# Conditioned residual stack: LSTM, convolution with state-space scan, LoRA, gated recurrence

A Trainium2 kernel in raw Bass, and a series of changes to it. Each change is traced through the code, then its result is given.

The sequence of 512 steps is cut into 32 chunks of 16 steps, and each engine runs a software pipeline over chunks: the LSTM works on chunk c, the convolution, scan and LoRA layers on chunk c - 1, and the gated recurrence of layer 3 trails by a further chunk and `LAG` steps. fp32 operands are split into bf16 high and low halves; the tensor engine forms the products in eight PSUM banks, the scalar engine does the activations, the vector engine the sums and splits, and gpsimd the low halves and the layer-3 leak and output. The 64 convolution taps of a chunk are spread over eight steps as filler on the vector engine. Each engine has its own instruction stream, and cumulative semaphores, one for each kind of result, order every exchange between them. Input and output chunks move by DMA from the sync queue.

## The inputs

The reference program's inputs, by name, type and shape:

~~~text
x: float32 [16, 512, 512]
cond_1024: float32 [16, 512]
L0_cond_Wx: float32 [512, 2048]
L0_cond_Wh: float32 [512, 2048]
L0_cond_b: float32 [2048]
L1_cond_conv_b: float32 [512]
L1_cond_Wp: float32 [512, 128]
L1_cond_bp: float32 [128]
L1_cond_Ws: float32 [512, 64]
L1_cond_bs: float32 [64]
L1_cond_A_log: float32 [64]
L1_cond_dt_log: float32 [64]
L1_cond_Wo: float32 [64, 512]
L1_cond_bo: float32 [512]
L2_cond_base_layer: float32 [512, 512]
L2_cond_w1: float32 [512, 512]
L2_cond_b1: float32 [512]
L2_cond_w2: float32 [512, 8192]
L2_cond_b2: float32 [8192]
L2_cond_ln_g: float32 [512]
L2_cond_ln_b: float32 [512]
L3_cond_W: float32 [512, 1024]
L3_cond_b: float32 [512]
L3_cond_alpha: float32 [512]
~~~

## The kernel

This version passes the check below.

~~~python
import concourse.bass as bass
from concourse import mybir
from contextlib import ExitStack
B = 16
T = 512
D = 512
P = 128
KT = D // P
S = 16
C = S * B
NCH = T // S
NG = 4 * D // P
NGIF = 3 * D // P
GIF = NGIF * B
W1 = KT * B
N = 64
TAPS = 16
R = 8
LAG = 4
EPS = 1e-5
PIECE = 4096
HALO = (TAPS - 1) * B
SMALL = {}
_at = 0
for _name, _n in (("cond", W1), ("b0", NG), ("conv_b", KT), ("bo", KT), ("b3", KT), ("b1", KT), ("ln_g", KT),
                  ("ln_b", KT), ("b2", 2 * KT * R), ("alpha", W1), ("bp", 1), ("bs", 1), ("a_dt", 2),
                  ("mask", C), ("ident", P)):
    SMALL[_name] = slice(_at, _at + _n)
    _at += _n
NSMALL = _at
DVE_VAR, DVE_NORM = 3, 5
DVE_AE = DVE_NORM + KT
DVE_LORA = 26
SETUP_DVE = DVE_LORA + 3 * KT + KT + 2
PE_HIDDEN = 2
CONV_OPS = TAPS * KT
CONV_PER = 9
SCAN_OPS = 9
XW_FIRST = 3
XW_COUNT = {3: 2, 4: 1, 5: 2, 6: 2, 7: 2, 8: 2, 9: 1, 10: 2, 11: 1, 12: 1}
XW_AT, _at = [], 0
for _s in range(S):
    XW_AT.append(range(_at, _at + XW_COUNT.get(_s, 0)))
    _at += XW_COUNT.get(_s, 0)
assert _at == NG
def lora_read(t):
    return DVE_LORA + (3 * t if t < KT else 2 * KT + t) + 1
N_PIECES = 7 + 2 * KT
def cond_resid_kernel(nc, xT, cond_row, small, pieces, outT):
    f32 = mybir.dt.float32
    bf16 = mybir.dt.bfloat16
    ALU = mybir.AluOpType
    ACT = mybir.ActivationFunctionType
    ctx = ExitStack()
    with ctx:
        def sb(name, cols, dt=f32, parts=P):
            return ctx.enter_context(nc.sbuf_tensor(name, [parts, cols], dt))
        def sem(name):
            return ctx.enter_context(nc.semaphore(name))
        wh = [sb(f"wh_{p}", KT * 4 * D, bf16) for p in ("hi", "lo")]
        wx = [sb(f"wx_{p}", KT * 4 * D, bf16) for p in ("hi", "lo")]
        m1 = [sb(f"base_wz_{p}", 2 * KT * D, bf16) for p in ("hi", "lo")]
        m2 = [sb(f"wg_wp_ws_wo_{p}", PIECE, bf16) for p in ("hi", "lo")]
        lra = [sb(f"lora_a_{p}", KT * P, bf16) for p in ("hi", "lo")]
        lrb = [sb(f"lora_b_{p}", D, bf16) for p in ("hi", "lo")]
        def whs(p, kt, ft):
            return wh[p][:, (kt * NG + ft) * P:(kt * NG + ft + 1) * P]
        def wxs(p, kt, ft):
            return wx[p][:, (kt * NG + ft) * P:(kt * NG + ft + 1) * P]
        def bases(p, kt, ot):
            return m1[p][:, kt * D + ot * P:kt * D + (ot + 1) * P]
        def wzs(p, kt, ot):
            return m1[p][:, (KT + kt) * D + ot * P:(KT + kt) * D + (ot + 1) * P]
        def wgs(p, kt, ot):
            return m2[p][:, kt * D + ot * P:kt * D + (ot + 1) * P]
        def wps(p, kt):
            return m2[p][:, KT * D + kt * P:KT * D + (kt + 1) * P]
        def wss(p, kt):
            return m2[p][:, KT * D + D + kt * P:KT * D + D + (kt + 1) * P]
        def wos(p, ot):
            return m2[p][0:N, KT * D + 2 * D + ot * P:KT * D + 2 * D + (ot + 1) * P]
        sp = sb("small_params", NSMALL)
        def par(name, k=None):
            a = SMALL[name]
            return sp[:, a] if k is None else sp[:, a.start + k:a.start + k + 1]
        leak = sb("leak", W1)
        ssm = sb("ssm_params", 8, parts=N)
        decay_t = sb("decay_tile", C, parts=N)
        xw = sb("xw", 2 * S * NG * B)
        x_in = sb("x_in", KT * C)
        x_s = [sb(f"x_{p}", KT * C, bf16) for p in ("hi", "lo")]
        x_res = sb("x_res", KT * C)
        x1 = sb("x1", KT * C)
        win = sb("win", KT * (HALO + C))
        conv = sb("conv", KT * C)
        conv_s = [sb(f"conv_{p}", KT * C, bf16) for p in ("hi", "lo")]
        win_s = conv_s
        x2, x2_s = conv, conv_s
        x3 = sb("x3", KT * C)
        x3_s = [sb(f"x3_{p}", KT * C, bf16) for p in ("hi", "lo")]
        zw = sb("zw", KT * C)
        z_c = sb("z_cur", S * W1)
        zw_c = sb("zw_cur", S * W1)
        outb = sb("outb", KT * C)
        gsum = sb("gate_sums", NG * B)
        fi = sb("sig_f_i", 2 * W1)
        cg = sb("c_and_g", 2 * W1)
        fcig = sb("fc_ig", 2 * W1)
        so = sb("sig_o", W1)
        tc = sb("tanh_c", W1)
        h0 = sb("h0", W1)
        h0_s = sb("h0_split", 2 * W1, bf16)
        s3 = sb("l3_sums", W1)
        gate3 = sb("l3_gate", W1)
        gz = sb("l3_gz", W1)
        hl = sb("l3_h_leak", W1)
        pre3 = sb("l3_pre", W1)
        h3 = sb("l3_h", W1)
        h3_s = sb("l3_h_split", 2 * W1, bf16)
        spa = sb("sp_terms", C, parts=N)
        spe = spl = spa
        spr = sb("sp_relu", C, parts=N)
        bt = sb("b_t", C, parts=N)
        ct = sb("c_t", C, parts=N)
        bu = sb("b_u", C, parts=N)
        vbt = sb("v_bt", C, parts=N)
        state = sb("state", C, parts=N)
        y = sb("y", C, parts=N)
        y_s = [sb(f"y_{p}", C, bf16, parts=N) for p in ("hi", "lo")]
        vm = sb("lora_v", C)
        v_s = [sb(f"lora_v_{p}", C, bf16) for p in ("hi", "lo")]
        crow = outb[0:B, 0:D]
        stats = sb("ln_stats", 16, parts=B)
        ae = x1
        hid = x2
        lrt = x3
        def pb(name):
            return ctx.enter_context(nc.psum_tensor(name, [P, 512], f32))
        p_gif, p_o, p_l3, p_x0, p_x1, p_m0, p_m1, p_p = (
            pb(n) for n in ("p_gif", "p_o", "p_l3", "p_x0", "p_x1", "p_m0", "p_m1", "p_proj"))
        p_x = [p_x0, p_x1]
        p_m = [p_m0, p_m1]
        small_in, piece_in = sem("small_in"), [sem("piece_in_even"), sem("piece_in_odd")]
        piece_split = sem("piece_split")
        x_loaded, res_loaded, out_stored = sem("x_loaded"), sem("res_loaded"), sem("out_stored")
        setup_dve, setup_act, setup_pe = sem("setup_dve"), sem("setup_act"), sem("setup_pe")
        x_split_hi, x_split_lo = sem("x_split_hi"), sem("x_split_lo")
        xw_mm, xw_done = sem("xw_mm"), sem("xw_done")
        gif_mm, o_mm = sem("gif_mm"), sem("o_mm")
        gif_part, gif_sum, o_part, o_sum = sem("gif_part"), sem("gif_sum"), sem("o_part"), sem("o_sum")
        g_tanh, fi_sig, o_sig, c_tanh = sem("g_tanh"), sem("fi_sig"), sem("o_sig"), sem("c_tanh")
        fcig_done, c_new, h0_f32, h0_split, x1_done = (sem(n) for n in ("fcig_done", "c_new", "h0_f32", "h0_split", "x1_done"))
        win_moved, win_hi, win_lo, u_mm, conv_op, conv_hi, conv_lo, proj_mm = (
            sem(n) for n in ("win_moved", "win_hi", "win_lo", "u_mm", "conv_op", "conv_hi", "conv_lo", "proj_mm"))
        sp_abs, c_done, sp_exp, sp_log, scan_op, wo_mm, x2_done, x2_hi, x2_lo = (
            sem(n) for n in ("sp_abs_done", "c_done", "sp_exp_done", "sp_log_done", "scan_op", "wo_mm", "x2_done",
                             "x2_hi_done", "x2_lo_done"))
        v_mm, v_op, l2_mm, x3_done, x3_hi, x3_lo, zw_mm, zw_done, z_moved = (
            sem(n) for n in ("v_mm", "v_op", "l2_mm", "x3_done", "x3_hi_done", "x3_lo_done", "zw_mm", "zw_done", "z_moved"))
        l3_mm, s3_part, s3_sum, l3_gate, l3_gz, l3_pre, l3_h, l3_split, l3_leak, l3_out = (
            sem(n) for n in ("l3_mm", "s3_part", "s3_sum", "l3_gate_done", "l3_gz_done", "l3_pre_done", "l3_h_done",
                             "l3_split", "l3_leak_done", "l3_out_done"))
        def kb(t, lo, n=W1):
            return t[:, lo:lo + n].rearrange("p (k b) -> p k b", b=B)
        def step_cols(t, s):
            return t[:, :].rearrange("p (k c) -> p k c", k=KT)[:, :, s * B:(s + 1) * B]
        def tile(t, k):
            return t[:, k * C:(k + 1) * C]
        def xw_slots(p):
            return xw[:, bass.ds(p * (S * NG * B), S * NG * B)].rearrange("p (t g) -> p t g", t=S)
        def xw_step(p, s):
            return xw[:, bass.ds(p * (S * NG * B) + s * NG * B, NG * B)].rearrange("p (g b) -> p g b", b=B)
        win_v = win[:, :].rearrange("p (k c) -> p k c", k=KT)
        x1_v = x1[:, :].rearrange("p (k c) -> p k c", k=KT)
        h0_v = h0_s[:, :].rearrange("p (k q b) -> p k q b", q=2, b=B)
        h3_v = h3_s[:, :].rearrange("p (k q b) -> p k q b", q=2, b=B)
        block = ctx.enter_context(nc.Block())
        def has_l0(c):
            return not isinstance(c, int) or c < NCH
        def has_mid(c):
            return not isinstance(c, int) or 1 <= c <= NCH
        def has_z(c):
            return not isinstance(c, int) or 2 <= c <= NCH + 1
        def has_l3(c, s):
            return not isinstance(c, int) or 0 <= S * (c - 2) + s - LAG < T
        def iterations(engine, body):
            for c in (0, 1, 2):
                body(c)
            with engine.Fori(3, NCH) as c:
                body(c)
            for c in (NCH, NCH + 1, NCH + 2):
                body(c)
        @block.sync
        def _(sync):
            sync.dma_start(sp[:, :], small).then_inc(small_in, 16)
            sync.dma_start(crow, cond_row).then_inc(small_in, 16)
            sync.dma_start(x_in[:, :], xT[0, :, :]).then_inc(x_loaded, 16)
            for n in range(N_PIECES):
                if 2 <= n < 8:
                    sync.wait_ge(piece_split, n - 1)
                elif n >= 8:
                    sync.wait_ge(setup_pe, PE_HIDDEN + n - 8)
                sync.dma_start(xw[:, (n % 2) * PIECE:(n % 2 + 1) * PIECE], pieces[n, :, :]).then_inc(piece_in[n % 2], 16)
            def body(c):
                if has_l0(c):
                    sync.wait_ge(x_split_hi, c + 1)
                    sync.wait_ge(x_split_lo, c + 1)
                    sync.dma_start(x_in[:, :], xT[c + 1, :, :]).then_inc(x_loaded, 16)
                    if not (isinstance(c, int) and c == 0):
                        sync.wait_ge(x1_done, S * c)
                    sync.dma_start(x_res[:, :], xT[c, :, :]).then_inc(res_loaded, 16)
                if not isinstance(c, int) or c >= 3:
                    sync.wait_ge(l3_out, S * (c - 2))
                    sync.dma_start(outT[c - 3, :, :], outb[:, :]).then_inc(out_stored, 16)
            iterations(sync, body)
            sync.wait_ge(out_stored, 16 * NCH)
            sync.wait_ge(x_loaded, 16 * (NCH + 1))
        @block.gpsimd
        def _(pool):
            def low(dst, src, hi, done, ready, n):
                pool.wait_ge(ready, n)
                nc.gpsimd.tensor_tensor(dst, src, hi, ALU.subtract).then_inc(done, 1)
            low(x_s[1][:, :], x_in[:, :], x_s[0][:, :], x_split_lo, x_split_hi, 1)
            def body(c):
                m = c - 1
                for s in range(S):
                    g3 = S * (c - 2) + s - LAG
                    if s == 0 and has_l0(c):
                        low(x_s[1][:, :], x_in[:, :], x_s[0][:, :], x_split_lo, x_split_hi, c + 2)
                    if s == 0 and has_z(c):
                        low(x3_s[1][:, :], x3[:, :], x3_s[0][:, :], x3_lo, x3_hi, c - 1)
                    if s == 1 and has_mid(c):
                        pool.wait_ge(win_hi, c)
                        nc.gpsimd.tensor_tensor(win_s[1][:, :].rearrange("p (k c) -> p k c", k=KT), win_v[:, :, HALO:],
                                                win_s[0][:, :].rearrange("p (k c) -> p k c", k=KT),
                                                ALU.subtract).then_inc(win_lo, 1)
                    if s == 8 and has_mid(c):
                        low(conv_s[1][:, :], conv[:, :], conv_s[0][:, :], conv_lo, conv_hi, c)
                    if s == 12 and has_mid(c):
                        low(x2_s[1][:, :], x2[:, :], x2_s[0][:, :], x2_lo, x2_hi, c)
                    if has_l3(c, s):
                        if not (isinstance(c, int) and c == 2 and s == LAG):
                            pool.wait_ge(l3_h, g3)
                            pool.wait_ge(l3_pre, g3)
                        else:
                            pool.wait_ge(setup_dve, SETUP_DVE)
                        nc.gpsimd.tensor_tensor(hl[:, :], h3[:, :], leak[:, :], ALU.mult).then_inc(l3_leak, 1)
                        if s == LAG and not (isinstance(c, int) and c == 2):
                            pool.wait_ge(out_stored, 16 * (c - 2))
                        pool.wait_ge(l3_h, g3 + 1)
                        t = (s - LAG) % S
                        nc.gpsimd.tensor_tensor(step_cols(outb, t), kb(z_c, t * W1), kb(h3, 0), ALU.add).then_inc(l3_out, 1)
            iterations(pool, body)
        SETUP_ACT = {}
        @block.scalar
        def _(act):
            done = [0]
            def setup(name, ins):
                ins.then_inc(setup_act, 1)
                done[0] += 1
                SETUP_ACT[name] = done[0]
            act.wait_ge(small_in, 32)
            setup("abs", nc.scalar.activation(ssm[:, 3:5], par("a_dt")[0:N, :], ACT.Abs))
            act.wait_ge(setup_act, 1)
            setup("exp", nc.scalar.activation(ssm[:, 5:7], ssm[:, 3:5], ACT.Exp, scale=-1.0))
            act.wait_ge(setup_act, 2)
            setup("log", nc.scalar.activation(ssm[:, 3:5], ssm[:, 5:7], ACT.Ln, bias=1.0))
            act.wait_ge(setup_dve, DVE_VAR)
            setup("std", nc.scalar.activation(stats[:, 9:10], stats[:, 8:9], ACT.Sqrt))
            act.wait_ge(setup_pe, 2)
            for it in range(KT):
                setup("gelu", nc.scalar.activation(hid[:, it * B:(it + 1) * B], p_p[:, 64 + it * B:64 + (it + 1) * B],
                                                   ACT.Gelu, bias=par("b1", it)))
            def high(dst, src, done, ready, n):
                act.wait_ge(ready, n)
                nc.scalar.activation(dst, src, ACT.Copy).then_inc(done, 1)
            def xw_out(q, par_, ft):
                act.wait_ge(xw_mm, NG * q + ft + 1)
                out = xw_slots(par_)[:, :, ft * B:(ft + 1) * B]
                nc.scalar.activation(out, p_x[ft % 2][:, 0:C].rearrange("p (t b) -> p t b", b=B), ACT.Identity,
                                     bias=par("b0", ft)).then_inc(xw_done, 1)
            high(x_s[0][:, :], x_in[:, :], x_split_hi, x_loaded, 16)
            act.wait_ge(setup_pe, PE_HIDDEN + 2 * KT)
            for ft in range(NG):
                xw_out(0, 0, ft)
            def body(c):
                for s in range(S):
                    g = S * c + s
                    g3 = S * (c - 2) + s - LAG
                    if s == 0 and has_l0(c):
                        act.wait_ge(xw_mm, NG * (c + 1))
                        high(x_s[0][:, :], x_in[:, :], x_split_hi, x_loaded, 16 * (c + 2))
                    if s == 0 and has_z(c):
                        high(x3_s[0][:, :], x3[:, :], x3_hi, x3_done, KT * (c - 1))
                    if has_l0(c):
                        act.wait_ge(gif_sum, g + 1)
                        nc.scalar.activation(cg[:, W1:2 * W1], gsum[:, 0:W1], ACT.Tanh).then_inc(g_tanh, 1)
                        nc.scalar.activation(fi[:, :], gsum[:, W1:3 * W1], ACT.Sigmoid).then_inc(fi_sig, 1)
                        act.wait_ge(o_sum, g + 1)
                        nc.scalar.activation(so[:, :], gsum[:, 3 * W1:4 * W1], ACT.Sigmoid).then_inc(o_sig, 1)
                        act.wait_ge(c_new, g + 1)
                        nc.scalar.activation(tc[:, :], cg[:, 0:W1], ACT.Tanh).then_inc(c_tanh, 1)
                    if has_l3(c, s):
                        act.wait_ge(s3_sum, g3 + 1)
                        nc.scalar.activation(gate3[:, :], s3[:, :], ACT.Sigmoid).then_inc(l3_gate, 1)
                        act.wait_ge(l3_pre, g3 + 1)
                        if not (isinstance(c, int) and c == 2 and s == LAG):
                            act.wait_ge(l3_split, 2 * g3 + 2)
                            act.wait_ge(l3_out, g3)
                        act.wait_ge(l3_leak, g3 + 1)
                        nc.scalar.activation(h3[:, :], pre3[:, :], ACT.Tanh).then_inc(l3_h, 1)
                    if s == 0 and has_mid(c):
                        act.wait_ge(win_moved, 2 * c)
                        nc.scalar.activation(win_s[0][:, :].rearrange("p (k c) -> p k c", k=KT), win_v[:, :, HALO:],
                                             ACT.Copy).then_inc(win_hi, 1)
                    if s == 7 and has_mid(c):
                        high(conv_s[0][:, :], conv[:, :], conv_hi, conv_op, CONV_OPS * c)
                    if s == 9 and has_mid(c):
                        act.wait_ge(proj_mm, c)
                        nc.scalar.activation(spa[:, :], p_p[0:N, 0:C], ACT.Abs, bias=par("bp")[0:N, :]).then_inc(sp_abs, 1)
                        nc.scalar.activation(ct[:, :], p_p[N:P, 0:C], ACT.Tanh, bias=par("bp")[N:P, :]).then_inc(c_done, 1)
                        act.wait_ge(sp_abs, c)
                        nc.scalar.activation(spe[:, :], spa[:, :], ACT.Exp, scale=-1.0).then_inc(sp_exp, 1)
                        act.wait_ge(sp_exp, c)
                        nc.scalar.activation(spl[:, :], spe[:, :], ACT.Ln, bias=1.0).then_inc(sp_log, 1)
                    if s == 11 and has_mid(c):
                        high(x2_s[0][:, :], x2[:, :], x2_hi, x2_done, KT * c)
                    if s in (2, 3) and has_z(c):
                        for ot in (2 * (s - 2), 2 * (s - 2) + 1):
                            act.wait_ge(zw_mm, KT * (c - 2) + 2 * (s - 2) + 2)
                            nc.scalar.activation(tile(zw, ot), p_m[ot // 2][:, (ot % 2) * C:(ot % 2 + 1) * C], ACT.Identity,
                                                 bias=par("b3", ot)).then_inc(zw_done, 1)
                    if has_l0(c):
                        for ft in XW_AT[s]:
                            xw_out(c + 1, (c + 1) % 2, ft)
            iterations(act, body)
        @block.tensor
        def _(pe):
            mm = nc.tensor.matmul
            def three(out, ws, xs, kts, first, last):
                todo = [(k, a, b) for k in kts for a, b in ((0, 0), (0, 1), (1, 0))]
                ins = None
                for n, (k, a, b) in enumerate(todo):
                    ins = mm(out, ws(a, k), xs(b, k), start=first and n == 0, stop=last and n == len(todo) - 1)
                return ins
            pe.wait_ge(setup_dve, DVE_NORM)
            for k in range(KT):
                ins = nc.tensor.transpose(p_p[:, k * B:(k + 1) * B], outb[0:B, k * P:(k + 1) * P], par("ident")[0:B, 0:B])
            ins.then_inc(setup_pe, 1)
            pe.wait_ge(piece_in[0], 16 * 4)
            pe.wait_ge(setup_dve, DVE_AE)
            for it in range(KT):
                for k in range(KT):
                    ins = mm(p_p[:, 64 + it * B:64 + (it + 1) * B], xw[:, k * D + it * P:k * D + (it + 1) * P],
                             ae[:, k * B:(k + 1) * B], start=k == 0, stop=k == KT - 1)
            ins.then_inc(setup_pe, 1)
            pe.wait_ge(setup_act, SETUP_ACT["gelu"])
            for t in range(2 * KT):
                n = 7 + t
                pe.wait_ge(piece_in[n % 2], 16 * (n // 2 + 1))
                if t >= 2:
                    pe.wait_ge(setup_dve, lora_read(t - 2))
                for r in range(R):
                    for k in range(KT):
                        ins = mm(p_m[t % 2][:, r * B:(r + 1) * B],
                                 xw[:, (n % 2) * PIECE + (k * R + r) * P:(n % 2) * PIECE + (k * R + r + 1) * P],
                                 hid[:, k * B:(k + 1) * B], start=k == 0, stop=k == KT - 1)
                ins.then_inc(setup_pe, 1)
            pe.wait_ge(setup_dve, lora_read(2 * KT - 1))
            for t in range(KT):
                ins = nc.tensor.transpose(p_p[:, t * P:(t + 1) * P], lrt[:, t * P:(t + 1) * P], par("ident"))
            ins.then_inc(setup_pe, 1)
            def xw_products(q, ft):
                if isinstance(q, int) and q == 0 and ft < 2:
                    pass
                else:
                    pe.wait_ge(xw_done, NG * q + ft - 1)
                three(p_x[ft % 2][:, 0:C], lambda a, k: wxs(a, k, ft), lambda b, k: tile(x_s[b], k), range(KT),
                      True, True).then_inc(xw_mm, 1)
            def lstm_products(c, s):
                pe.wait_ge(h0_split, 2 * (S * c + s) + 2)
                for ft in range(NG):
                    bank, at = (p_gif, ft) if ft < NGIF else (p_o, ft - NGIF)
                    for k in range(KT):
                        mm(bank[:, at * 2 * B:(at + 1) * 2 * B], whs(0, k, ft), h0_s[:, k * 2 * B:(k + 1) * 2 * B],
                           start=k == 0, stop=False)
                    for k in range(KT):
                        ins = mm(bank[:, at * 2 * B:at * 2 * B + B], whs(1, k, ft), h0_s[:, k * 2 * B:k * 2 * B + B],
                                 start=False, stop=k == KT - 1)
                    if ft == NGIF - 1:
                        ins.then_inc(gif_mm, 1)
                ins.then_inc(o_mm, 1)
            def l3_products(g3):
                pe.wait_ge(l3_split, 2 * g3 + 2)
                for ot in range(KT):
                    for k in range(KT):
                        mm(p_l3[:, ot * 2 * B:(ot + 1) * 2 * B], wgs(0, k, ot), h3_s[:, k * 2 * B:(k + 1) * 2 * B],
                           start=k == 0, stop=False)
                    for k in range(KT):
                        ins = mm(p_l3[:, ot * 2 * B:ot * 2 * B + B], wgs(1, k, ot), h3_s[:, k * 2 * B:k * 2 * B + B],
                                 start=False, stop=k == KT - 1)
                ins.then_inc(l3_mm, 1)
            pe.wait_ge(piece_split, 6)
            pe.wait_ge(setup_dve, SETUP_DVE)
            pe.wait_ge(x_split_hi, 1)
            pe.wait_ge(x_split_lo, 1)
            for ft in range(NG):
                xw_products(0, ft)
            def body(c):
                for s in range(S):
                    if has_l0(c):
                        lstm_products(c, s)
                    if s in (1, 2) and has_z(c):
                        if s == 1:
                            pe.wait_ge(x3_hi, c - 1)
                            pe.wait_ge(x3_lo, c - 1)
                        for ot in (2 * (s - 1), 2 * (s - 1) + 1):
                            three(p_m[ot // 2][:, (ot % 2) * C:(ot % 2 + 1) * C], lambda a, k: wzs(a, k, ot),
                                  lambda b, k: tile(x3_s[b], k), range(KT), True, True).then_inc(zw_mm, 1)
                    if s == 4 and has_mid(c):
                        pe.wait_ge(win_hi, c)
                        pe.wait_ge(win_lo, c)
                        three(p_p[:, C:2 * C], lambda a, k: wss(a, k), lambda b, k: tile(win_s[b], k), range(KT),
                              True, True).then_inc(u_mm, 1)
                    if s == 9 and has_mid(c):
                        pe.wait_ge(conv_hi, c)
                        pe.wait_ge(conv_lo, c)
                        three(p_p[:, 0:C], lambda a, k: wps(a, k), lambda b, k: tile(conv_s[b], k), range(KT),
                              True, True).then_inc(proj_mm, 1)
                    if s == 11 and has_mid(c):
                        pe.wait_ge(scan_op, SCAN_OPS * c)
                        for ot in range(KT):
                            three(p_m[ot // 2][:, (ot % 2) * C:(ot % 2 + 1) * C], lambda a, k: wos(a, ot),
                                  lambda b, k: y_s[b][:, :], (0,), True, True).then_inc(wo_mm, 1)
                    if s == 13 and has_mid(c):
                        pe.wait_ge(x2_hi, c)
                        pe.wait_ge(x2_lo, c)
                        three(p_p[:, 0:C], lambda a, k: lra[a][:, k * P:(k + 1) * P], lambda b, k: tile(x2_s[b], k),
                              range(KT), True, True).then_inc(v_mm, 1)
                    if s in (14, 15) and has_mid(c):
                        pe.wait_ge(v_op, 3 * c)
                        for ot in (2 * (s - 14), 2 * (s - 14) + 1):
                            out = p_m[ot // 2][:, (ot % 2) * C:(ot % 2 + 1) * C]
                            three(out, lambda a, k: bases(a, k, ot), lambda b, k: tile(x2_s[b], k), range(KT), True, False)
                            three(out, lambda a, k: lrb[a][:, ot * P:(ot + 1) * P], lambda b, k: v_s[b][:, :], (0,),
                                  False, True).then_inc(l2_mm, 1)
                    if has_l0(c) and XW_AT[s]:
                        if s == XW_FIRST:
                            pe.wait_ge(x_split_hi, c + 2)
                            pe.wait_ge(x_split_lo, c + 2)
                        for ft in XW_AT[s]:
                            xw_products(c + 1, ft)
                    if has_l3(c, s):
                        l3_products(S * (c - 2) + s - LAG)
            iterations(pe, body)
        @block.vector
        def _(dve):
            tt, ts, stt = nc.vector.tensor_tensor, nc.vector.tensor_scalar, nc.vector.scalar_tensor_tensor
            n_setup = [0]
            def setup(ins):
                ins.then_inc(setup_dve, 1)
                n_setup[0] += 1
            def settled():
                dve.wait_ge(setup_dve, n_setup[0])
            dve.wait_ge(small_in, 32)
            setup(nc.vector.bn_stats(stats[:, 0:6], crow))
            settled()
            setup(nc.vector.bn_aggr(stats[:, 6:8], stats[:, 0:6]))
            settled()
            setup(ts(stats[:, 8:9], stats[:, 7:8], EPS, None, ALU.add))
            assert n_setup[0] == DVE_VAR
            dve.wait_ge(setup_act, SETUP_ACT["std"])
            setup(nc.vector.reciprocal(stats[:, 10:11], stats[:, 9:10]))
            settled()
            setup(ts(crow, crow, stats[:, 6:7], stats[:, 10:11], ALU.subtract, ALU.mult))
            assert n_setup[0] == DVE_NORM
            dve.wait_ge(setup_pe, 1)
            for k in range(KT):
                setup(ts(ae[:, k * B:(k + 1) * B], p_p[:, k * B:(k + 1) * B], par("ln_g", k), par("ln_b", k),
                         ALU.mult, ALU.add))
            assert n_setup[0] == DVE_AE
            setup(stt(ssm[:, 0:2], par("a_dt")[0:N, :], 0.0, ssm[:, 3:5], ALU.max, ALU.add))
            settled()
            setup(tt(ssm[:, 2:3], ssm[:, 0:1], ssm[:, 1:2], ALU.mult))
            setup(nc.vector.memset(decay_t[:, :], 1.0))
            settled()
            setup(ts(ssm[:, 2:3], ssm[:, 2:3], -1.0, 1.0, ALU.mult, ALU.add))
            setup(nc.vector.memset(decay_t[:, :].rearrange("p (b t) -> p b t", t=S)[:, :, 0], 0.0))
            settled()
            setup(ts(decay_t[:, :], decay_t[:, :], ssm[:, 2:3], None, ALU.mult))
            setup(nc.vector.memset(cg[:, :], 0.0))
            setup(nc.vector.memset(win[:, :], 0.0))
            setup(nc.vector.memset(state[:, :], 0.0))
            setup(ts(leak[:, :], par("alpha"), -1.0, 1.0, ALU.mult, ALU.add))
            setup(nc.vector.tensor_copy(h3[:, :], par("cond")))
            for v, done in ((h0_v, h0_split), (h3_v, l3_split)):
                nc.vector.tensor_copy(v[:, :, 0, :], kb(par("cond"), 0)).then_inc(done, 1)
                dve.wait_ge(done, 1)
                tt(v[:, :, 1, :], kb(par("cond"), 0), v[:, :, 0, :], ALU.subtract).then_inc(done, 1)
            places = [(wh, 0), (wh, PIECE), (wx, 0), (wx, PIECE), (m1, 0), (m2, 0)]
            for n, (dst, at) in enumerate(places):
                src = xw[:, (n % 2) * PIECE:(n % 2 + 1) * PIECE]
                dve.wait_ge(piece_in[n % 2], 16 * (n // 2 + 1))
                setup(nc.vector.tensor_copy(dst[0][:, at:at + PIECE], src))
                settled()
                tt(dst[1][:, at:at + PIECE], src, dst[0][:, at:at + PIECE], ALU.subtract).then_inc(piece_split, 1)
            assert n_setup[0] == DVE_LORA
            for t in range(2 * KT):
                dve.wait_ge(setup_pe, 3 + t)
                if t == KT:
                    settled()
                b2 = sp[:, SMALL["b2"].start + t * R:SMALL["b2"].start + (t + 1) * R]
                out = lrt[:, (t % KT) * P:(t % KT + 1) * P].rearrange("p (b r) -> p r b", r=R)
                setup(tt(out, p_m[t % 2][:, 0:P].rearrange("p (r b) -> p r b", b=B),
                         b2.unsqueeze(2).to_broadcast([P, R, B]), ALU.add))
                settled()
                if t < KT:
                    a = lra[0][:, t * P:(t + 1) * P]
                    setup(nc.vector.tensor_copy(a, lrt[:, t * P:(t + 1) * P]))
                    settled()
                    setup(tt(lra[1][:, t * P:(t + 1) * P], lrt[:, t * P:(t + 1) * P], a, ALU.subtract))
            dve.wait_ge(setup_pe, 3 + 2 * KT)
            setup(nc.vector.tensor_copy(lrb[0][:, :], p_p[:, :]))
            settled()
            setup(tt(lrb[1][:, :], p_p[:, :], lrb[0][:, :], ALU.subtract))
            assert n_setup[0] == SETUP_DVE, n_setup[0]
            settled()
            def conv_tap(c, n):
                j, k = divmod(n, KT)
                base = CONV_OPS * (c - 1)
                src = win[:, k * (HALO + C) + j * B:k * (HALO + C) + j * B + C]
                w = sp[:, SMALL["cond"].start + k * B + j:SMALL["cond"].start + k * B + j + 1]
                if j == 0:
                    ins = ts(tile(conv, k), src, w, par("conv_b", k), ALU.mult, ALU.add)
                else:
                    dve.wait_ge(conv_op, base + n - KT + 1)
                    ins = stt(tile(conv, k), src, w, tile(conv, k), ALU.mult, ALU.add)
                ins.then_inc(conv_op, 1)
            def lstm_step(c, s):
                g = S * c + s
                p = c % 2
                dve.wait_ge(gif_mm, g + 1)
                if s == 0:
                    dve.wait_ge(xw_done, NG * (c + 1))
                    dve.wait_ge(res_loaded, 16 * (c + 1))
                lo = p_gif[:, 0:2 * GIF].rearrange("p (k q b) -> p k q b", q=2, b=B)
                tt(kb(gsum, 0, GIF), lo[:, :, 1, :], xw_step(p, s)[:, 0:NGIF, :], ALU.add).then_inc(gif_part, 1)
                dve.wait_ge(gif_part, g + 1)
                tt(kb(gsum, 0, GIF), lo[:, :, 0, :], kb(gsum, 0, GIF), ALU.add).then_inc(gif_sum, 1)
                dve.wait_ge(o_mm, g + 1)
                lo = p_o[:, 0:2 * W1].rearrange("p (k q b) -> p k q b", q=2, b=B)
                tt(kb(gsum, GIF), lo[:, :, 1, :], xw_step(p, s)[:, NGIF:NG, :], ALU.add).then_inc(o_part, 1)
                dve.wait_ge(o_part, g + 1)
                tt(kb(gsum, GIF), lo[:, :, 0, :], kb(gsum, GIF), ALU.add).then_inc(o_sum, 1)
                dve.wait_ge(g_tanh, g + 1)
                dve.wait_ge(fi_sig, g + 1)
                tt(fcig[:, :], fi[:, :], cg[:, :], ALU.mult).then_inc(fcig_done, 1)
                dve.wait_ge(fcig_done, g + 1)
                tt(cg[:, 0:W1], fcig[:, 0:W1], fcig[:, W1:2 * W1], ALU.add).then_inc(c_new, 1)
                dve.wait_ge(o_sig, g + 1)
                dve.wait_ge(c_tanh, g + 1)
                tt(h0_v[:, :, 0, :], kb(so, 0), kb(tc, 0), ALU.mult).then_inc(h0_split, 1)
                tt(h0[:, :], so[:, :], tc[:, :], ALU.mult).then_inc(h0_f32, 1)
                dve.wait_ge(h0_f32, g + 1)
                dve.wait_ge(h0_split, 2 * g + 3)
                tt(h0_v[:, :, 1, :], kb(h0, 0), h0_v[:, :, 0, :], ALU.subtract).then_inc(h0_split, 1)
                tt(step_cols(x1, s), step_cols(x_res, s), kb(h0, 0), ALU.add).then_inc(x1_done, 1)
            def body(c):
                m = c - 1
                for s in range(S):
                    g3 = S * (c - 2) + s - LAG
                    if s == 0 and has_mid(c):
                        dve.wait_ge(x1_done, S * c)
                        if not (isinstance(c, int) and c == 1):
                            dve.wait_ge(win_lo, c - 1)
                            dve.wait_ge(conv_op, CONV_OPS * (c - 1))
                        nc.vector.tensor_copy(win_v[:, :, 0:HALO], win_v[:, :, C:C + HALO]).then_inc(win_moved, 1)
                        dve.wait_ge(win_moved, 2 * c - 1)
                        nc.vector.tensor_copy(win_v[:, :, HALO:HALO + C], x1_v).then_inc(win_moved, 1)
                    if has_l0(c):
                        lstm_step(c, s)
                    if s == LAG and has_z(c):
                        if not (isinstance(c, int) and c == 2):
                            dve.wait_ge(l3_out, S * (c - 2))
                        nc.vector.tensor_copy(z_c[:, :].rearrange("p (t k b) -> p k t b", k=KT, b=B),
                                              x3[:, :].rearrange("p (k t b) -> p k t b", k=KT, b=B)).then_inc(z_moved, 1)
                        dve.wait_ge(zw_done, KT * (c - 1))
                        nc.vector.tensor_copy(zw_c[:, :].rearrange("p (t k b) -> p k t b", k=KT, b=B),
                                              zw[:, :].rearrange("p (k t b) -> p k t b", k=KT, b=B)).then_inc(z_moved, 1)
                        dve.wait_ge(z_moved, 2 * (c - 1))
                    if s == 0 and has_mid(c):
                        dve.wait_ge(win_moved, 2 * c)
                    conv_now = list(range(CONV_PER * s, min(CONV_PER * (s + 1), CONV_OPS))) if has_mid(c) else []
                    if has_l3(c, s):
                        t = (s - LAG) % S
                        dve.wait_ge(l3_mm, g3 + 1)
                        v = p_l3[:, 0:2 * W1].rearrange("p (k q b) -> p k q b", q=2, b=B)
                        tt(kb(s3, 0), v[:, :, 1, :], kb(zw_c, t * W1), ALU.add).then_inc(s3_part, 1)
                        dve.wait_ge(s3_part, g3 + 1)
                        tt(kb(s3, 0), v[:, :, 0, :], kb(s3, 0), ALU.add).then_inc(s3_sum, 1)
                        for n in conv_now[:2]:
                            conv_tap(c, n)
                        dve.wait_ge(l3_gate, g3 + 1)
                        tt(gz[:, :], gate3[:, :], z_c[:, t * W1:(t + 1) * W1], ALU.mult).then_inc(l3_gz, 1)
                        dve.wait_ge(l3_gz, g3 + 1)
                        dve.wait_ge(l3_leak, g3 + 1)
                        tt(pre3[:, :], gz[:, :], hl[:, :], ALU.add).then_inc(l3_pre, 1)
                        for n in conv_now[2:4]:
                            conv_tap(c, n)
                        dve.wait_ge(l3_h, g3 + 1)
                        nc.vector.tensor_copy(h3_v[:, :, 0, :], kb(h3, 0)).then_inc(l3_split, 1)
                        dve.wait_ge(l3_split, 2 * g3 + 3)
                        tt(h3_v[:, :, 1, :], kb(h3, 0), h3_v[:, :, 0, :], ALU.subtract).then_inc(l3_split, 1)
                        conv_now = conv_now[4:]
                    for n in conv_now:
                        conv_tap(c, n)
                    if s == 10 and has_mid(c):
                        q = SCAN_OPS * (c - 1)
                        dve.wait_ge(sp_abs, c)
                        dve.wait_ge(c_done, c)
                        dve.wait_ge(u_mm, c)
                        ts(spr[:, :], p_p[0:N, 0:C], par("bp")[0:N, :], 0.0, ALU.add, ALU.max).then_inc(scan_op, 1)
                        dve.wait_ge(scan_op, q + 1)
                        dve.wait_ge(sp_log, c)
                        tt(bt[:, :], spr[:, :], spl[:, :], ALU.add).then_inc(scan_op, 1)
                        dve.wait_ge(scan_op, q + 2)
                        stt(bu[:, :], p_p[0:N, C:2 * C], par("bs")[0:N, :], bt[:, :], ALU.add, ALU.mult).then_inc(scan_op, 1)
                        dve.wait_ge(scan_op, q + 3)
                        ts(vbt[:, :].rearrange("p (b t) -> p t b", t=S), bu[:, :].rearrange("p (t b) -> p t b", b=B),
                           ssm[:, 1:2], None, ALU.mult).then_inc(scan_op, 1)
                        dve.wait_ge(scan_op, q + 4)
                        first = vbt[:, :].rearrange("p (b t) -> p b t", t=S)[:, :, 0]
                        last = state[:, :].rearrange("p (b t) -> p b t", t=S)[:, :, S - 1]
                        stt(first, last, ssm[:, 2:3], first, ALU.mult, ALU.add).then_inc(scan_op, 1)
                        dve.wait_ge(scan_op, q + 5)
                        nc.vector.tensor_tensor_scan(state[:, :], decay_t[:, :], vbt[:, :], 0.0, ALU.mult,
                                                     ALU.add).then_inc(scan_op, 1)
                        dve.wait_ge(scan_op, q + 6)
                        tt(y[:, :].rearrange("p (t b) -> p t b", b=B), state[:, :].rearrange("p (b t) -> p t b", t=S),
                           ct[:, :].rearrange("p (t b) -> p t b", b=B), ALU.mult).then_inc(scan_op, 1)
                        dve.wait_ge(scan_op, q + 7)
                        nc.vector.tensor_copy(y_s[0][:, :], y[:, :]).then_inc(scan_op, 1)
                        dve.wait_ge(scan_op, q + 8)
                        tt(y_s[1][:, :], y[:, :], y_s[0][:, :], ALU.subtract).then_inc(scan_op, 1)
                    if s == 11 and has_mid(c):
                        for ot in range(KT):
                            dve.wait_ge(wo_mm, KT * (c - 1) + KT)
                            win_k = win[:, ot * (HALO + C) + HALO:(ot + 1) * (HALO + C)]
                            stt(tile(x2, ot), p_m[ot // 2][:, (ot % 2) * C:(ot % 2 + 1) * C], par("bo", ot), win_k,
                                ALU.add, ALU.add).then_inc(x2_done, 1)
                    if s == 13 and has_mid(c):
                        dve.wait_ge(v_mm, c)
                        base = 3 * (c - 1)
                        tt(vm[:, :], p_p[:, 0:C], par("mask"), ALU.mult).then_inc(v_op, 1)
                        dve.wait_ge(v_op, base + 1)
                        nc.vector.tensor_copy(v_s[0][:, :], vm[:, :]).then_inc(v_op, 1)
                        dve.wait_ge(v_op, base + 2)
                        tt(v_s[1][:, :], vm[:, :], v_s[0][:, :], ALU.subtract).then_inc(v_op, 1)
                    if s in (14, 15) and has_mid(c):
                        for ot in (2 * (s - 14), 2 * (s - 14) + 1):
                            dve.wait_ge(l2_mm, KT * (c - 1) + 2 * (s - 14) + 2)
                            stt(tile(x3, ot), tile(x2, ot), 2.0, p_m[ot // 2][:, (ot % 2) * C:(ot % 2 + 1) * C],
                                ALU.mult, ALU.add).then_inc(x3_done, 1)
            iterations(dve, body)
_OUT = "out_dram"
def kernel(**inputs):
    import numpy as np
    import concourse.bacc as bacc
    from concourse.bass_utils import run_bass_kernel_spmd
    a = {k: np.asarray(v) for k, v in inputs.items()}
    f32 = np.float32
    def tiles(w):
        return w.reshape(w.shape[0] // P, P, -1).transpose(1, 0, 2).reshape(P, -1)
    def column(v):
        return v.reshape(-1, P).T
    xt = a["x"].reshape(B, NCH, S, KT, P).transpose(1, 4, 3, 2, 0).reshape(NCH, P, KT * C)
    xt = np.concatenate([xt, np.zeros((1, P, KT * C), f32)])
    gates = [3, 1, 0, 2]
    def by_gate(w):
        return np.concatenate([w[..., g * D:(g + 1) * D] for g in gates], axis=-1)
    small = np.zeros((P, NSMALL), f32)
    def put(name, v, rows=slice(0, P)):
        small[rows, SMALL[name]] = v
    cond = a["cond_1024"]
    put("cond", tiles(cond.T))
    put("b0", column(by_gate(a["L0_cond_b"])))
    put("conv_b", column(a["L1_cond_conv_b"]))
    put("bo", column(a["L1_cond_bo"]))
    put("b3", column(a["L3_cond_b"]))
    put("b1", column(a["L2_cond_b1"]))
    put("ln_g", column(a["L2_cond_ln_g"]))
    put("ln_b", column(a["L2_cond_ln_b"]))
    put("b2", a["L2_cond_b2"].reshape(2 * KT, P, R).transpose(1, 0, 2).reshape(P, -1))
    put("alpha", np.repeat(column(a["L3_cond_alpha"]), B, axis=1))
    put("bp", a["L1_cond_bp"].reshape(P, 1))
    put("bs", a["L1_cond_bs"].reshape(N, 1), slice(0, N))
    put("a_dt", np.stack([a["L1_cond_A_log"], a["L1_cond_dt_log"]], axis=1), slice(0, N))
    put("mask", np.tile(np.repeat(np.eye(B, dtype=f32), R, axis=0), (1, S)))
    put("ident", np.eye(P, dtype=f32))
    pieces = np.zeros((N_PIECES, P, PIECE), f32)
    for n, w in ((0, a["L0_cond_Wh"]), (2, a["L0_cond_Wx"])):
        t = tiles(by_gate(w))
        pieces[n], pieces[n + 1] = t[:, :PIECE], t[:, PIECE:]
    w3 = a["L3_cond_W"]
    pieces[4] = np.concatenate([tiles(a["L2_cond_base_layer"]), tiles(w3[:, D:].T)], axis=1)
    ws = a["L1_cond_Ws"]
    pieces[5, :, :KT * D + 2 * D] = np.concatenate(
        [tiles(w3[:, :D].T), tiles(a["L1_cond_Wp"]), tiles(np.concatenate([ws, ws], axis=1))], axis=1)
    pieces[5, :N, KT * D + 2 * D:KT * D + 3 * D] = a["L1_cond_Wo"]
    pieces[6, :, :KT * D] = tiles(a["L2_cond_w1"])
    w2 = a["L2_cond_w2"].reshape(KT, P, 2 * KT, P, R).transpose(2, 1, 0, 4, 3)
    pieces[7:] = w2.reshape(2 * KT, P, PIECE)
    arrays = {"xT_dram": xt, "cond_dram": np.ascontiguousarray(cond), "small_dram": small, "pieces_dram": pieces}
    nc = bacc.Bacc("TRN2", target_bir_lowering=False, num_devices=1)
    f = mybir.dt.float32
    args = [nc.dram_tensor(k, v.shape, f, kind="ExternalInput").ap() for k, v in arrays.items()]
    out = nc.dram_tensor(_OUT, (NCH, P, KT * C), f, kind="ExternalOutput").ap()
    cond_resid_kernel(nc, *args, out)
    r = run_bass_kernel_spmd(nc, [arrays], core_ids=[0])
    got = np.asarray(r.results[0][_OUT]).reshape(NCH, P, KT, S, B)
    return np.ascontiguousarray(got.transpose(4, 0, 3, 2, 1).reshape(B, T, D))
~~~

## The check

Each version is built for the chip and then run in the instruction-level simulator with its race detector on. The run must end, and the outputs must be finite and agree with the reference within bounds. A version can fail by a data race (a PSUM bank conflict among them), a semaphore race, a deadlock, NaN or inf, wrong values, a read of memory that it has not written, or a refusal by the build. The simulator fills memory that was never written with NaN and refuses most reads of bytes that still belong to an earlier tile.

## Change 1, to the kernel above

~~~diff
--- before.py
+++ after.py
@@ -408,6 +408,8 @@
                 xw_products(0, ft)
             def body(c):
                 for s in range(S):
+                    if has_l3(c, s):
+                        l3_products(S * (c - 2) + s - LAG)
                     if has_l0(c):
                         lstm_products(c, s)
                     if s in (1, 2) and has_z(c):
~~~

This change adds a call to `l3_products` at the start of each tensor step that has layer-3 work, while the existing call at the end of the step stays. Two things are to be checked: whether the count in `l3_mm` that the vector engine waits for still stands for the finished products of that step, and whether every write of `p_l3` is ordered against the vector reads of `p_l3`.

Inside `l3_products` the last matmul carries `ins.then_inc(l3_mm, 1)`, and a step with layer-3 work now calls it twice with the same `g3`. At c = 2, s = 4, `g3` is 0: the opening call takes `l3_mm` to 1, the closing call to 2. The vector engine waits for `g3 + 1` = 1, so the opening call alone releases it, and the count no longer stands for the step's writes.

The closing call waits for `l3_split` at `2 * g3 + 2` = 2, which the two setup increments already gave. Ahead of it, `win_hi`, `win_lo` and `xw_done` concern earlier steps. The vector engine has passed `o_mm`, which covers the tensor queue through `lstm_products`. Behind that come 12 matmuls for `u_mm`, 12 for `xw_mm` and the closing call's 32. Those 32 write `p_l3` unordered against `tt(kb(s3, 0), v[:, :, 1, :], kb(zw_c, t * W1), ALU.add)`. Both touch every quadrant of one bank, which the Trainium skill's PSUM page forbids two engines to do together. This is a data race.

Verdict: it fails with a data race.

Result: the version failed with a data race.

~~~text
PsumBankConflict: PSUM bank conflict (core 0): DVE READ(p_l3) and the earlier PE WRITE(p_l3) both use PSUM bank 2, partitions 0-31, and nothing orders them: the earlier instruction is PE instruction #5860 and engine DVE is only synchronized with PE instructions through #5804. Two engines may not access one 2048-byte PSUM bank within the same 32-partition quadrant at the same time, reads included and whether or not their bytes overlap (here partitions 0-127 on PE and 0-127 on DVE): the bank is one single-ported RAM per partition and the hardware does not arbitrate. On trn2 the NEFF runs to completion and NRT reports TRAINIUM_NC_ERROR_TYPE_PSUM_COLLISION (NRT_EXEC_COMPLETED_WITH_ERR, code 1004), a colliding read can return corrupted data and a colliding Activation or DVE write is mostly dropped; measured for every pairing of a PE write, an Activation read or write and a DVE read or write in one block, clean across quadrants and across banks. Order the two with a semaphore wait, or put them on different banks. (neuron-cc's scheduler fences such pairs, in a pass concourse does not run; Tile serializes the accesses to each PSUM bank.)
[cut]
~~~

## Change 2, to the kernel above

~~~diff
--- before.py
+++ after.py
@@ -377,19 +377,23 @@
                     pe.wait_ge(xw_done, NG * q + ft - 1)
                 three(p_x[ft % 2][:, 0:C], lambda a, k: wxs(a, k, ft), lambda b, k: tile(x_s[b], k), range(KT),
                       True, True).then_inc(xw_mm, 1)
+            def gate_products(bank, fts, wait_low):
+                for n, ft in enumerate(fts):
+                    for k in range(KT):
+                        mm(bank[:, n * 2 * B:n * 2 * B + B], whs(1, k, ft), h0_s[:, k * 2 * B:k * 2 * B + B],
+                           start=n == 0 and k == 0, stop=False, skip_group_check=True)
+                if wait_low is not None:
+                    pe.wait_ge(h0_split, wait_low)
+                for n, ft in enumerate(fts):
+                    for k in range(KT):
+                        ins = mm(bank[:, n * 2 * B:(n + 1) * 2 * B], whs(0, k, ft), h0_s[:, k * 2 * B:(k + 1) * 2 * B],
+                                 start=False, stop=ft == fts[-1] and k == KT - 1, skip_group_check=True)
+                return ins
             def lstm_products(c, s):
-                pe.wait_ge(h0_split, 2 * (S * c + s) + 2)
-                for ft in range(NG):
-                    bank, at = (p_gif, ft) if ft < NGIF else (p_o, ft - NGIF)
-                    for k in range(KT):
-                        mm(bank[:, at * 2 * B:(at + 1) * 2 * B], whs(0, k, ft), h0_s[:, k * 2 * B:(k + 1) * 2 * B],
-                           start=k == 0, stop=False)
-                    for k in range(KT):
-                        ins = mm(bank[:, at * 2 * B:at * 2 * B + B], whs(1, k, ft), h0_s[:, k * 2 * B:k * 2 * B + B],
-                                 start=False, stop=k == KT - 1)
-                    if ft == NGIF - 1:
-                        ins.then_inc(gif_mm, 1)
-                ins.then_inc(o_mm, 1)
+                g = S * c + s
+                pe.wait_ge(h0_split, 2 * g + 1)
+                gate_products(p_gif, range(NGIF), 2 * g + 2).then_inc(gif_mm, 1)
+                gate_products(p_o, range(NGIF, NG), None).then_inc(o_mm, 1)
             def l3_products(g3):
                 pe.wait_ge(l3_split, 2 * g3 + 2)
                 for ot in range(KT):
~~~

This change splits the LSTM products into a low-weight pass that begins on the high half of `h0_s` and a high-weight pass after the low half, with one `start` per bank. Two things are to be checked: whether every column of `p_gif` and `p_o` begins each step from a fresh sum, and whether `h0_split` at `2 * g + 1` covers the earlier reads of `p_gif` and `p_o`.

`p_gif` holds 12 groups of 32 columns and `p_o` holds four. In each bank only the first low-weight matmul has `start=n == 0 and k == 0` true. The Trainium skill's PSUM page states that this flag clears the written bits of the whole bank over the quadrants written, here all four, and that other matmuls overwrite where the bit is clear and add where it is set. So in each group the low pass overwrites the first 16 columns at k = 0 and adds for k = 1 to 3. The high pass adds to those 16 and overwrites the other 16 at its own k = 0. Every column starts fresh.

`h0_split` gets two setup increments and two per step, so `2 * g + 1` is the high-half write of step g - 1. That write follows waits for that step's `o_sig` and `c_tanh`, which the scalar engine gives after `gif_sum` and `o_sum`, so the four bank reads are complete. The low half is first read behind `2 * g + 2`, and `h0_s` is rewritten only after `o_mm`.

Verdict: it passes the check.

Result: the version passed the check.

## Change 3, on top of change 2

~~~diff
--- before.py
+++ after.py
@@ -292,14 +292,6 @@
                         high(x_s[0][:, :], x_in[:, :], x_split_hi, x_loaded, 16 * (c + 2))
                     if s == 0 and has_z(c):
                         high(x3_s[0][:, :], x3[:, :], x3_hi, x3_done, KT * (c - 1))
-                    if has_l0(c):
-                        act.wait_ge(gif_sum, g + 1)
-                        nc.scalar.activation(cg[:, W1:2 * W1], gsum[:, 0:W1], ACT.Tanh).then_inc(g_tanh, 1)
-                        nc.scalar.activation(fi[:, :], gsum[:, W1:3 * W1], ACT.Sigmoid).then_inc(fi_sig, 1)
-                        act.wait_ge(o_sum, g + 1)
-                        nc.scalar.activation(so[:, :], gsum[:, 3 * W1:4 * W1], ACT.Sigmoid).then_inc(o_sig, 1)
-                        act.wait_ge(c_new, g + 1)
-                        nc.scalar.activation(tc[:, :], cg[:, 0:W1], ACT.Tanh).then_inc(c_tanh, 1)
                     if has_l3(c, s):
                         act.wait_ge(s3_sum, g3 + 1)
                         nc.scalar.activation(gate3[:, :], s3[:, :], ACT.Sigmoid).then_inc(l3_gate, 1)
@@ -309,6 +301,14 @@
                             act.wait_ge(l3_out, g3)
                         act.wait_ge(l3_leak, g3 + 1)
                         nc.scalar.activation(h3[:, :], pre3[:, :], ACT.Tanh).then_inc(l3_h, 1)
+                    if has_l0(c):
+                        act.wait_ge(gif_sum, g + 1)
+                        nc.scalar.activation(fi[:, :], gsum[:, W1:3 * W1], ACT.Sigmoid).then_inc(fi_sig, 1)
+                        nc.scalar.activation(cg[:, W1:2 * W1], gsum[:, 0:W1], ACT.Tanh).then_inc(g_tanh, 1)
+                        act.wait_ge(o_sum, g + 1)
+                        nc.scalar.activation(so[:, :], gsum[:, 3 * W1:4 * W1], ACT.Sigmoid).then_inc(o_sig, 1)
+                        act.wait_ge(c_new, g + 1)
+                        nc.scalar.activation(tc[:, :], cg[:, 0:W1], ACT.Tanh).then_inc(c_tanh, 1)
                     if s == 0 and has_mid(c):
                         act.wait_ge(win_moved, 2 * c)
                         nc.scalar.activation(win_s[0][:, :].rearrange("p (k c) -> p k c", k=KT), win_v[:, :, HALO:],
@@ -412,6 +412,8 @@
                 xw_products(0, ft)
             def body(c):
                 for s in range(S):
+                    if has_l3(c, s):
+                        l3_products(S * (c - 2) + s - LAG)
                     if has_l0(c):
                         lstm_products(c, s)
                     if s in (1, 2) and has_z(c):
@@ -454,8 +456,6 @@
                             pe.wait_ge(x_split_lo, c + 2)
                         for ft in XW_AT[s]:
                             xw_products(c + 1, ft)
-                    if has_l3(c, s):
-                        l3_products(S * (c - 2) + s - LAG)
             iterations(pe, body)
         @block.vector
         def _(dve):
@@ -540,7 +540,7 @@
                     dve.wait_ge(conv_op, base + n - KT + 1)
                     ins = stt(tile(conv, k), src, w, tile(conv, k), ALU.mult, ALU.add)
                 ins.then_inc(conv_op, 1)
-            def lstm_step(c, s):
+            def lstm_step(c, s, taps):
                 g = S * c + s
                 p = c % 2
                 dve.wait_ge(gif_mm, g + 1)
@@ -561,6 +561,8 @@
                 tt(fcig[:, :], fi[:, :], cg[:, :], ALU.mult).then_inc(fcig_done, 1)
                 dve.wait_ge(fcig_done, g + 1)
                 tt(cg[:, 0:W1], fcig[:, 0:W1], fcig[:, W1:2 * W1], ALU.add).then_inc(c_new, 1)
+                for n in taps:
+                    conv_tap(c, n)
                 dve.wait_ge(o_sig, g + 1)
                 dve.wait_ge(c_tanh, g + 1)
                 tt(h0_v[:, :, 0, :], kb(so, 0), kb(tc, 0), ALU.mult).then_inc(h0_split, 1)
@@ -581,8 +583,6 @@
                         nc.vector.tensor_copy(win_v[:, :, 0:HALO], win_v[:, :, C:C + HALO]).then_inc(win_moved, 1)
                         dve.wait_ge(win_moved, 2 * c - 1)
                         nc.vector.tensor_copy(win_v[:, :, HALO:HALO + C], x1_v).then_inc(win_moved, 1)
-                    if has_l0(c):
-                        lstm_step(c, s)
                     if s == LAG and has_z(c):
                         if not (isinstance(c, int) and c == 2):
                             dve.wait_ge(l3_out, S * (c - 2))
@@ -602,22 +602,27 @@
                         tt(kb(s3, 0), v[:, :, 1, :], kb(zw_c, t * W1), ALU.add).then_inc(s3_part, 1)
                         dve.wait_ge(s3_part, g3 + 1)
                         tt(kb(s3, 0), v[:, :, 0, :], kb(s3, 0), ALU.add).then_inc(s3_sum, 1)
-                        for n in conv_now[:2]:
+                        for n in conv_now[:1]:
                             conv_tap(c, n)
                         dve.wait_ge(l3_gate, g3 + 1)
                         tt(gz[:, :], gate3[:, :], z_c[:, t * W1:(t + 1) * W1], ALU.mult).then_inc(l3_gz, 1)
                         dve.wait_ge(l3_gz, g3 + 1)
                         dve.wait_ge(l3_leak, g3 + 1)
                         tt(pre3[:, :], gz[:, :], hl[:, :], ALU.add).then_inc(l3_pre, 1)
-                        for n in conv_now[2:4]:
+                        for n in conv_now[1:2]:
                             conv_tap(c, n)
                         dve.wait_ge(l3_h, g3 + 1)
                         nc.vector.tensor_copy(h3_v[:, :, 0, :], kb(h3, 0)).then_inc(l3_split, 1)
                         dve.wait_ge(l3_split, 2 * g3 + 3)
                         tt(h3_v[:, :, 1, :], kb(h3, 0), h3_v[:, :, 0, :], ALU.subtract).then_inc(l3_split, 1)
-                        conv_now = conv_now[4:]
-                    for n in conv_now:
-                        conv_tap(c, n)
+                        conv_now = conv_now[2:]
+                    if has_l0(c):
+                        for n in conv_now[:-1]:
+                            conv_tap(c, n)
+                        lstm_step(c, s, conv_now[-1:])
+                    else:
+                        for n in conv_now:
+                            conv_tap(c, n)
                     if s == 10 and has_mid(c):
                         q = SCAN_OPS * (c - 1)
                         dve.wait_ge(sp_abs, c)
~~~

This change places each step's layer-3 work before its LSTM work on the tensor, scalar and vector engines, swaps two activations, and moves one convolution tap into `lstm_step`. Two things are to be checked: whether every wait in the new order can be met by work not queued behind it, and whether each `conv_tap` is issued once, in an order its `conv_op` wait allows.

In a step, `l3_products` needs `l3_split` at `2 * g3 + 2`: two setup increments plus two per earlier `g3`, so the vector engine gave it a step before. The vector part then needs `l3_mm`, `l3_gate` (scalar, after `s3_sum`), `l3_leak` (gpsimd, after `l3_h` and `l3_pre` at `g3`) and `l3_h` (scalar, after `l3_pre`). None needs an LSTM value of the same step. The LSTM half needs `h0_split` up to `2 * g + 2`, also a step old. The two swapped activations share the `gif_sum` wait, and the vector engine awaits both of their counts.

Steps 0 to 6 have nine taps and step 7 has tap 63, which makes 64 = `CONV_OPS`. With layer 3 they go one, one, six, and `conv_now[-1:]` inside `lstm_step`; without it eight and one; without the LSTM the plain loop takes the rest. The order ascends, so tap n finds tap n - 4 queued ahead. In chunk 1 tap 63 sits behind `c_new`, and the scalar wait for `conv_op` sits behind `c_tanh`, which needs only `c_new`. No circle forms.

Verdict: it passes the check.

Result: the version passed the check.

## Change 4, to the kernel above

~~~diff
--- before.py
+++ after.py
@@ -292,14 +292,6 @@
                         high(x_s[0][:, :], x_in[:, :], x_split_hi, x_loaded, 16 * (c + 2))
                     if s == 0 and has_z(c):
                         high(x3_s[0][:, :], x3[:, :], x3_hi, x3_done, KT * (c - 1))
-                    if has_l0(c):
-                        act.wait_ge(gif_sum, g + 1)
-                        nc.scalar.activation(cg[:, W1:2 * W1], gsum[:, 0:W1], ACT.Tanh).then_inc(g_tanh, 1)
-                        nc.scalar.activation(fi[:, :], gsum[:, W1:3 * W1], ACT.Sigmoid).then_inc(fi_sig, 1)
-                        act.wait_ge(o_sum, g + 1)
-                        nc.scalar.activation(so[:, :], gsum[:, 3 * W1:4 * W1], ACT.Sigmoid).then_inc(o_sig, 1)
-                        act.wait_ge(c_new, g + 1)
-                        nc.scalar.activation(tc[:, :], cg[:, 0:W1], ACT.Tanh).then_inc(c_tanh, 1)
                     if has_l3(c, s):
                         act.wait_ge(s3_sum, g3 + 1)
                         nc.scalar.activation(gate3[:, :], s3[:, :], ACT.Sigmoid).then_inc(l3_gate, 1)
@@ -309,6 +301,14 @@
                             act.wait_ge(l3_out, g3)
                         act.wait_ge(l3_leak, g3 + 1)
                         nc.scalar.activation(h3[:, :], pre3[:, :], ACT.Tanh).then_inc(l3_h, 1)
+                    if has_l0(c):
+                        act.wait_ge(gif_sum, g + 1)
+                        nc.scalar.activation(fi[:, :], gsum[:, W1:3 * W1], ACT.Sigmoid).then_inc(fi_sig, 1)
+                        nc.scalar.activation(cg[:, W1:2 * W1], gsum[:, 0:W1], ACT.Tanh).then_inc(g_tanh, 1)
+                        act.wait_ge(o_sum, g + 1)
+                        nc.scalar.activation(so[:, :], gsum[:, 3 * W1:4 * W1], ACT.Sigmoid).then_inc(o_sig, 1)
+                        act.wait_ge(c_new, g + 1)
+                        nc.scalar.activation(tc[:, :], cg[:, 0:W1], ACT.Tanh).then_inc(c_tanh, 1)
                     if s == 0 and has_mid(c):
                         act.wait_ge(win_moved, 2 * c)
                         nc.scalar.activation(win_s[0][:, :].rearrange("p (k c) -> p k c", k=KT), win_v[:, :, HALO:],
@@ -450,8 +450,6 @@
                             pe.wait_ge(x_split_lo, c + 2)
                         for ft in XW_AT[s]:
                             xw_products(c + 1, ft)
-                    if has_l3(c, s):
-                        l3_products(S * (c - 2) + s - LAG)
             iterations(pe, body)
         @block.vector
         def _(dve):
@@ -536,7 +534,7 @@
                     dve.wait_ge(conv_op, base + n - KT + 1)
                     ins = stt(tile(conv, k), src, w, tile(conv, k), ALU.mult, ALU.add)
                 ins.then_inc(conv_op, 1)
-            def lstm_step(c, s):
+            def lstm_step(c, s, taps):
                 g = S * c + s
                 p = c % 2
                 dve.wait_ge(gif_mm, g + 1)
@@ -577,8 +575,6 @@
                         nc.vector.tensor_copy(win_v[:, :, 0:HALO], win_v[:, :, C:C + HALO]).then_inc(win_moved, 1)
                         dve.wait_ge(win_moved, 2 * c - 1)
                         nc.vector.tensor_copy(win_v[:, :, HALO:HALO + C], x1_v).then_inc(win_moved, 1)
-                    if has_l0(c):
-                        lstm_step(c, s)
                     if s == LAG and has_z(c):
                         if not (isinstance(c, int) and c == 2):
                             dve.wait_ge(l3_out, S * (c - 2))
@@ -598,22 +594,27 @@
                         tt(kb(s3, 0), v[:, :, 1, :], kb(zw_c, t * W1), ALU.add).then_inc(s3_part, 1)
                         dve.wait_ge(s3_part, g3 + 1)
                         tt(kb(s3, 0), v[:, :, 0, :], kb(s3, 0), ALU.add).then_inc(s3_sum, 1)
-                        for n in conv_now[:2]:
+                        for n in conv_now[:1]:
                             conv_tap(c, n)
                         dve.wait_ge(l3_gate, g3 + 1)
                         tt(gz[:, :], gate3[:, :], z_c[:, t * W1:(t + 1) * W1], ALU.mult).then_inc(l3_gz, 1)
                         dve.wait_ge(l3_gz, g3 + 1)
                         dve.wait_ge(l3_leak, g3 + 1)
                         tt(pre3[:, :], gz[:, :], hl[:, :], ALU.add).then_inc(l3_pre, 1)
-                        for n in conv_now[2:4]:
+                        for n in conv_now[1:2]:
                             conv_tap(c, n)
                         dve.wait_ge(l3_h, g3 + 1)
                         nc.vector.tensor_copy(h3_v[:, :, 0, :], kb(h3, 0)).then_inc(l3_split, 1)
                         dve.wait_ge(l3_split, 2 * g3 + 3)
                         tt(h3_v[:, :, 1, :], kb(h3, 0), h3_v[:, :, 0, :], ALU.subtract).then_inc(l3_split, 1)
-                        conv_now = conv_now[4:]
-                    for n in conv_now:
-                        conv_tap(c, n)
+                        conv_now = conv_now[2:]
+                    if has_l0(c):
+                        for n in conv_now[1:]:
+                            conv_tap(c, n)
+                        lstm_step(c, s, conv_now[:1])
+                    else:
+                        for n in conv_now:
+                            conv_tap(c, n)
                     if s == 10 and has_mid(c):
                         q = SCAN_OPS * (c - 1)
                         dve.wait_ge(sp_abs, c)
~~~

This change puts layer-3 work before LSTM work on the scalar and vector engines, removes the `l3_products` call at the end of the tensor step, and gives `lstm_step` a `taps` argument. Two things are to be checked: whether `l3_mm` receives every increment the vector engine waits for, and whether each `conv_tap` is issued once, in an order its `conv_op` wait allows.

`ins.then_inc(l3_mm, 1)` is the last line of `l3_products`, and the diff deletes the call to that function from the tensor step. `l3_mm` stays 0, while the vector engine waits for `g3 + 1` = 1 from c = 2, s = 4 on. That is a fault, but the vector engine reaches all of chunk 1 before it.

In chunk 1 there is no layer-3 work, and at s = 0 `conv_now` is 0 to 8. The loop `for n in conv_now[1:]:` issues taps 1 to 8. Tap 0 goes to `lstm_step` as `taps`, whose body does not issue it. Taps 1, 2 and 3 have j = 0 and write column tiles 1, 2 and 3 of `conv`. Tap 4 has j = 1, k = 0 and waits for `conv_op` at 0 + 4 - 4 + 1 = 1, which tap 1's increment satisfies.

Tap 4 then reads `tile(conv, k)`, columns 0 to 255. Through `hid = x2`, the setup gelu wrote only columns 0 to 63, and tap 0 was the write of all 256. Tap 4 reads 192 unwritten columns.

Verdict: it reads memory that it has not written, or goes out of bounds.

Result: the version read memory that it had not written, or went out of bounds.

~~~text
RuntimeError: Attempt to read data for sbuf tensor conv (id: 29) accessed memory that's partially uninitialized
~~~
